# A change to a kernel

A Trainium2 kernel in raw Bass. Each change is traced through the code before it is run; then its result is given, and at the end why.

## The inputs

From the reference program:

~~~python
kernel_name = 'mk_gps_d2_gnn_r16_cf0e25'
~~~

The reference program's inputs, by name, type and shape:

~~~text
x: float32 [3125, 256]
src: int32 [100000]
dst: int32 [100000]
edge_weight: float32 [100000]
L0_gnn_eps: float32 [1]
L0_gnn_W1: float32 [256, 512]
L0_gnn_b1: float32 [512]
L0_gnn_W2: float32 [512, 256]
L0_gnn_b2: float32 [256]
L0_gnn_gamma: float32 [256]
L0_gnn_beta: float32 [256]
L0_mix_t: float32 [4]
L0_mix_w_qkv: float32 [256, 384]
L0_mix_mem_kv: float32 [2, 4, 32, 4]
L0_mix_w_out: float32 [128, 256]
L0_mix_b_out: float32 [256]
L0_mix_g_out: float32 [256]
L0_mix_g_pre: float32 [256]
L0_ffn_Wg: float32 [8, 256]
L0_ffn_bg: float32 [8]
L0_ffn_W1: float32 [8, 1024, 256]
L0_ffn_b1: float32 [8, 1024]
L0_ffn_W2: float32 [8, 256, 1024]
L0_ffn_b2: float32 [8, 256]
L1_gnn_W1: float32 [256, 256]
L1_gnn_b1: float32 [256]
L1_gnn_W2: float32 [256, 256]
L1_gnn_b2: float32 [256]
L1_mix_w_qkv: float32 [1536, 256]
L1_mix_w_out: float32 [256, 512]
L1_mix_b_out: float32 [256]
L1_ffn_Wr: float32 [256, 8]
L1_ffn_W1s: float32 [256, 1024]
L1_ffn_b1s: float32 [1024]
L1_ffn_W2s: float32 [1024, 256]
L1_ffn_b2s: float32 [256]
L1_ffn_W1p: float32 [8, 256, 1024]
L1_ffn_b1p: float32 [8, 1024]
L1_ffn_W2p: float32 [8, 1024, 256]
L1_ffn_b2p: float32 [8, 256]
~~~

## The kernel

This version passes the check below. Parts that the changes do not touch are left out, as marked.

~~~python
from contextlib import ExitStack
import concourse.bass as bass
from concourse import mybir
F32 = mybir.dt.float32
I32 = mybir.dt.int32
BF16 = mybir.dt.bfloat16
F32R = mybir.dt.float32r
ALU = mybir.AluOpType
ACT = mybir.ActivationFunctionType
AX = mybir.AxisListType.X
AXY = mybir.AxisListType.XY
N = 3125
D = 256
T = 25
G = 7
NP = T * 128
LAST = N - (T - 1) * 128
EDGES = 100000
# ... lines 19 to 22 left out
WG = 13
FIRSTS = 784
WN = WG * 128
# ... lines 26 to 28 left out
NSLOT = 32
SURE = 2 * N // 256 + 1
TS = 256
# ... lines 32 to 51 left out
    def add(self, ins):
        self.n += 1
        ins.then_inc(self.sem, 1)
# ... lines 55 to 57 left out
def program(nc, ctx, a, out):
    at, sems = {}, {}
    def S(name):
        if name not in sems:
            sems[name] = ctx.enter_context(nc.semaphore(name))
        return sems[name]
# ... lines 64 to 71 left out
    DEG = dram("deg", (2 * WN,))
# ... lines 73 to 78 left out
    XT = sb("XT", [128, 2, NP])
# ... lines 80 to 85 left out
    DR = sb("DR", [128, NP])
    R1 = sb("R1", [128, 2, 8 * TS])
    SC = sb("SC", [128, 4, 512])
    CB = sb("CB", [128, 128 * 4 + 8 + 1 + 32 + WG + 128 + T + 2])
    ident, tri = CB[:, 0:128], CB[:, 128:256]
    mask32, mask64 = CB[:, 256:384], CB[:, 384:512]
    iota8, vmask, starts = CB[:, 512:520], CB[:, 520:521], CB[:, 521:553]
    w2h = CB[:, 553:553 + WG]
# ... lines 94 to 96 left out
    ones = sb("ones", [128, 128])
# ... lines 98 to 118 left out
    flagi = sb("flagi", [1, 1], I32)
# ... lines 120 to 126 left out
    B = [b[:, :] for b in bankt]
    h_all = H[:, :, :].rearrange("p c n -> p (c n)")
    x_all = X[:, :, :].rearrange("p t d -> p (t d)")
    r1_all = R1[:, :, :].rearrange("p a n -> p (a n)")
    sc_all = SC[:, :, :].rearrange("p a n -> p (a n)")
# ... lines 132 to 135 left out
    rowi = r1_all[:, 0:WN].bitcast(I32).rearrange("p (g n) -> p g n", g=WG)
    rowf = DR[:, 0:WN].rearrange("p (g n) -> p g n", g=WG)
    edges = h_all[:, 0:3 * WN].rearrange("p (g n k) -> p g n k", g=WG, k=3)
    edges_i = h_all[:, 0:3 * WN].bitcast(I32).rearrange("p (g n k) -> p g n k", g=WG, k=3)
    edst, esrc = edges_i[:, :, :, 0], edges_i[:, :, :, 1]
    wrel, wlo, eew = edges[:, :, :, 0], edges[:, :, :, 1], edges[:, :, :, 2]
    wok, whii = (t.rearrange("p (g n) -> p g n", g=WG) for t in (r1_all[:, 0:WN], wide_wb[:, 8540:8540 + WN]))
    wkey = wok
    wprod = [wide_wb[:, i:i + 128] for i in range(2944, 2944 + 2 * WN, 128)]
# ... lines 145 to 151 stand in the diff
    lo2, key2 = keys(DR, 1600), keys(DR, 0)
    PARTS = 3
    parts2 = [t[:, o:o + PARTS * n].bitcast(BF16).rearrange("p (w k two) -> p w k two", k=PARTS, two=2)
              for t, o, n in ((WB, 6400, 512), (r1_all, 2528, 512), (r1_all, 0, 512), (r1_all, 1536, WINDOWS - 1536))]
    left = [WB[:, 6400 + WINDOWS:6400 + WINDOWS + 512], h_all[:, 3 * WN:3 * WN + 512],
            WB[:, 6400 + WINDOWS:6400 + WINDOWS + 512], r1_all[:, 1853:2365]]
    iota16 = r1_all[:, 1764:1828].bitcast(BF16)
    slot16 = r1_all[:, 1828:1853].bitcast(BF16)
# ... lines 160 to 201 left out
                    zero[:, 0:T * UNCOVERED].rearrange("p (h d) -> p h d", d=UNCOVERED)).then_inc(S("fill"), 16)
    def sets_dve(e, c):
        e.memset(X[:, T - 1, :], 0.0).then_inc(S("set"), 1)
# ... lines 205 to 210 stand in the diff
    COUNTED = 7
    def windows_dve(e, c):
        e.wait_ge(S("first"), 16)
        e.tensor_copy(firstf, firsts).then_inc(S("set"), 1)
        e.wait_ge(S("set"), 5)
        for g in range(COUNTED):
            c.add(e.tensor_scalar(below[:, g, :], firstf, w2h[:, g:g + 1], None, ALU.is_lt, ALU.add, accum_out=cnt4[:, g:g + 1]))
        c.wait()
        c.add(e.tensor_scalar(row4[:, 0:COUNTED], cnt4[:, 0:COUNTED], 1.0, 0.0, ALU.subtract, ALU.max))
        e.wait_ge(S("mix0_act"), M0A_PLACES)
# ... lines 221 to 225 left out
    def windows_act(e):
        e.wait_ge(S("consts"), 16)
        e.wait_ge(S("set"), 5)
        for g in range(COUNTED, WG):
            e.activation(below[:, g, :], firstf, ACT.Sign, scale=-1.0, bias=w2h[:, g:g + 1],
                         accum_out=cnt4[:, g:g + 1]).then_inc(S("mix0_act"), 1)
    def begins_dve(e, c):
        e.wait_ge(S("drow"), 16 * WG)
        for g in range(WG):
            c.add(e.tensor_scalar(rowf[:, g, :], rowi[:, g, :], w2h[:, g:g + 1], None, ALU.is_lt, ALU.add, accum_out=beg4[:, g:g + 1]))
# ... lines 236 to 245 left out
        for g in range(WG):
            e.indirect_dma_start(h_all[:, 384 * g:384 * (g + 1)].bitcast(I32), None, a["edges"].rearrange("(r k) -> r k", k=3),
                                 bass.IndirectOffsetOnAxis(ap=beg4i[:, g:g + 1], axis=0)).then_inc(S("edges"), 16)
# ... lines 249 to 255 stand in the diff
        e.wait_ge(S("good"), 1)
        e.tensor_scalar(deg2, deg2, goodc, None, ALU.mult).then_inc(S("degrees"), 1)
# ... lines 258 to 264 stand in the diff
            c.add(place_dve(e, g))
        c.wait()
# ... lines 267 to 276 stand in the diff
        e.scalar_tensor_tensor(wlo, whii.bitcast(I32), -128.0, esrc, ALU.mult, ALU.add).then_inc(S("wkey"), 1)
    def tiles_dve(e, c):
        e.wait_ge(S("wkey"), 1)
# ... lines 280 to 286 stand in the diff
    def twice(v):
        return v.unsqueeze(2).to_broadcast([128, v.shape[1], 2])
    def fill_of(f):
        o = windows_of(f)
        return B[4 + f][:, 0:o.stop - o.start]
    def part_of(f):
        o = windows_of(f)
        return B[6 + f % 2][:, 0:o.stop - o.start]
    def turn_keys_pe(e, v, f, bank):
        for g in range(4 * f, min(4 * f + 4, WG)):
            m = e.transpose(B[bank][:, (g - 4 * f) * 128:(g - 4 * f + 1) * 128], v[:, g, :], ident)
        return m
    def places_pe(e):
        e.wait_ge(S("wkey"), 1)
        for f in range(FILLS):
            turn_keys_pe(e, wlo, f, 4 + f).then_inc(S("keyT"), 1)
    def keys_pe(e):
        e.wait_ge(S("wkey"), 2)
        for f in range(FILLS):
            e.wait_ge(S("lo16"), f + 1)
            turn_keys_pe(e, wkey, f, 4 + f).then_inc(S("keyT"), 1)
    def total_pe(e):
        e.wait_ge(S("set"), 4)
        e.wait_ge(S("inside"), 1)
# ... lines 311 to 327 stand in the diff
        if f < 2:
            e.wait_ge(S("key16"), f + 3)
        else:
            e.wait_ge(S("key16"), dve_step(f - 2, 0))
        turn_keys_pe(e, eew, f, 6 + f % 2).then_inc(S("keyT"), 1)
    def highs_act(e, f):
        e.wait_ge(S("keyT"), 2 * FILLS + f + 1)
        e.copy(parts2[f][:, :, 0, :], twice(part_of(f))).then_inc(S("lo16"), 1)
# ... lines 336 to 339 left out
    def rest_of(f):
        o = windows_of(f)
        return left[f][:, 0:o.stop - o.start]
    def first_rest_dve(e, f):
        e.wait_ge(S("lo16"), act_step(f, 0))
        e.tensor_tensor(rest_of(f), part_of(f), parts2[f][:, :, 0, 0], ALU.subtract).then_inc(S("key16"), 1)
    def mids_act(e, f):
        e.wait_ge(S("key16"), dve_step(f, 0))
        e.copy(parts2[f][:, :, 1, :], twice(rest_of(f))).then_inc(S("lo16"), 1)
    def second_rest_dve(e, f):
        e.wait_ge(S("lo16"), act_step(f, 1))
        e.tensor_tensor(rest_of(f), rest_of(f), parts2[f][:, :, 1, 0], ALU.subtract).then_inc(S("key16"), 1)
    def lows_act(e, f):
        e.wait_ge(S("key16"), dve_step(f, 1))
        e.copy(parts2[f][:, :, 2, :], twice(rest_of(f))).then_inc(S("lo16"), 1)
# ... lines 355 to 361 left out
    def add_pe(e, k, p, ready):
# ... lines 363 to 366 left out
        for j in range(n):
            for c in range(2):
                t = e.transpose(B[4 + p % 2][:, j * D + c * 128:j * D + (c + 1) * 128],
                                (XT, H)[k // 2][:, c, (t0 + j) * 128:(t0 + j + 1) * 128], ident)
# ... lines 371 to 380 left out
        ts = normed_tiles(k, g)
# ... lines 382 to 404 left out
    def norm_act(e, k, spare=None):
        for g in range(G):
# ... lines 407 to 411 left out
            for t in ts:
                e.activation(XN[:, t, :], X[:, t, :], ACT.Identity, scale=rstd[:, t:t + 1],
                             bias=nbias[:, t:t + 1]).then_inc(S("xn"), 1)
# ... lines 415 to 419 left out
    def turn_pe(e, k, g):
        ts = normed_tiles(k, g)
        for c in range(2):
# ... lines 423 to 425 left out
            for j, t in enumerate(ts):
                if c == 0:
                    e.wait_ge(S("xn"), T * k + t + 1)
                m = e.transpose(bk[:, j * 128:(j + 1) * 128], XN[:, t, c * 128:(c + 1) * 128], ident)
            m.then_inc(S("xT"), 1)
    BOTH = {1: (3, 4, 5, 6)}
    def turn_act(e, k, g):
        ts = normed_tiles(k, g)
        e.wait_ge(S("xT"), 2 * (G * k + g) + 1)
        e.copy(XT[:, 0, ts[0] * 128:(ts[-1] + 1) * 128], B[2 * g % 4][:, 0:len(ts) * 128]).then_inc(S("xt0"), 1)
        if g in BOTH.get(k, ()):
            e.wait_ge(S("xT"), 2 * (G * k + g) + 2)
            e.copy(XT[:, 1, ts[0] * 128:(ts[-1] + 1) * 128], B[(2 * g + 1) % 4][:, 0:len(ts) * 128]).then_inc(S("xt1"), 1)
    def turn_dve(e, k, g):
        if g in BOTH.get(k, ()):
            return
        ts = normed_tiles(k, g)
        e.wait_ge(S("xT"), 2 * (G * k + g) + 2)
        e.tensor_copy(XT[:, 1, ts[0] * 128:(ts[-1] + 1) * 128], B[(2 * g + 1) % 4][:, 0:len(ts) * 128]).then_inc(S("xt1"), 1)
    def scores_pe(e, k, g):
        e.wait_ge(S("xt0"), G * k + g + 1)
        e.wait_ge(S("xt1"), G * k + g + 1)
        for t in normed_tiles(k, g):
            for c in range(2):
                m = e.matmul(B[7][:, t * 8:t * 8 + 128].rearrange("p (r k) -> p r k", k=8), XT[:, c, t * 128:(t + 1) * 128],
# ... lines 451 to 454 left out
    def warm_pe(e, bank, n):
        for _ in range(n):
            e.matmul(B[bank][:, 0:128], ident, tri, start=True, stop=True)
    def norm_pe(e, k, ready=None):
        for g in range(G):
# ... lines 460 to 464 left out
            if ready is None:
                warm_pe(e, 7, 6)
# ... lines 467 to 496 left out
        def tile(self, i, k):
            o = self.base + k * self.space + (128 + k) * i
            return self.wide[:, o:o + 128 + (k == 2)]
# ... lines 500 to 585 left out
    def first_norm_act(e):
        for g in range(G):
# ... lines 588 to 592 left out
            for t in ts:
                e.activation(XN[:, t, :], X[:, t, :], ACT.Identity, scale=rstd[:, t:t + 1],
                             bias=nbias[:, t:t + 1]).then_inc(S("xn"), 1)
# ... lines 596 to 601 left out
    def first_products_act(e, t):
        e.wait_ge(S("mix0_dve"), M0V_RS + (t >= 12) + (t >= 20) + 1)
        e.wait_ge(S("qk"), t + 1)
        e.activation(sections[t // 22].qkv(t % 22), qk_bank(t)[:, 0:384].rearrange("p (k c) -> p k c", k=3), ACT.Copy,
                     scale=rs[:, t:t + 1]).then_inc(S("qkv"), 1)
# ... lines 607 to 612 left out
    def first_products_pe(e, g):
        if g == 0:
            e.wait_ge(S("mix0_dve"), M0V_W + 2)
        e.wait_ge(S("xt0"), g + 1)
        e.wait_ge(S("xt1"), g + 1)
        for t in tiles_of(g):
            if t >= 4:
                e.wait_ge(S("qkv"), t - 3)
            e.matmul(qk_bank(t)[:, 0:384], XT[:, 0, t * 128:(t + 1) * 128], gw[:, 0, :], start=True, stop=False)
            e.matmul(qk_bank(t)[:, 0:384], XT[:, 1, t * 128:(t + 1) * 128], gw[:, 1, :], start=False, stop=True).then_inc(S("qk"), 1)
    def mix0_pe(e):
        e.wait_ge(S("mix0_dve"), M0V_KMAX + 1)
        e.transpose(B[0][:, 0:128], km, ident).then_inc(S("mix0_pe"), 1)
        e.wait_ge(S("mix0_dve"), M0V_DIAG + 1)
        e.matmul(B[1][:, 0:128], ones[:, :], km, start=True, stop=True).then_inc(S("mix0_pe"), 1)
        warm_pe(e, 2, 24)
        total_pe(e)
        e.wait_ge(S("mix0_act"), M0A_MEM + 1)
        e.wait_ge(S("mix0_act"), M0A_KEXP + 4)
# ... lines 632 to 638 left out
        e.transpose(B[0][:, 0:128], km, ident).then_inc(S("mix0_pe"), 1)
        e.wait_ge(S("mix0_dve"), M0V_CTX + 1)
        e.matmul(B[1][:, 0:D], kb, wo0, start=True, stop=True).then_inc(S("mix0_pe"), 1)
        for j in range(G + 1):
            if j < G:
# ... lines 644 to 648 left out
                for k, t in enumerate(tiles_of(j)):
                    m = e.transpose(B[j % 2][:, k * 128:(k + 1) * 128], QT[t], ident)
# ... lines 651 to 658 left out
    def outs_pe(e, j):
        e.wait_ge(S("qt"), j + 1)
        if j == 1:
            e.wait_ge(S("key16"), 2)
# ... lines 663 to 671 left out
    def x_sum_act(e, tiles):
        for t in tiles:
            e.activation(X[:, t, :], X[:, t, :], ACT.Identity, scale=grow[:, t:t + 1], bias=nbias[:, t:t + 1]).then_inc(S("xsum"), 1)
    def mix0_act(e):
# ... lines 676 to 681 left out
        for i, (_, k, t0, n) in enumerate(groups):
            e.wait_ge(S("mix0_dve"), M0V_KSUB + i + 1)
            k = k[:, 0:full_of(t0, n), :]
            e.activation(k, k, ACT.Exp).then_inc(S("mix0_act"), 1)
        e.wait_ge(S("mix0_dve"), M0V_KSUB + 4)
        e.activation(KT[T - 1][0:LAST, 0:128], KT[T - 1][0:LAST, 0:128], ACT.Exp).then_inc(S("mix0_act"), 1)
        e.wait_ge(S("mix0_dve"), M0V_MEM + 1)
        e.activation(memkT[:, :], memkT[:, :], ACT.Exp).then_inc(S("mix0_act"), 1)
        x_sum_act(e, range(8, T))
        keys_act(e)
        for j in range(G + 1):
            if j < G:
# ... lines 694 to 697 left out
                e.copy(qt[j % 2][:, 0:n], B[j % 2][:, 0:n]).then_inc(S("qt"), 1)
# ... lines 699 to 701 left out
            for t in ts:
                e.wait_ge(S("ot"), min(t // 2 * 2 + 2, T))
                if t >= 4:
                    e.wait_ge(S("sq"), t - 3)
                e.activation(junk[t % 4], out_of(t), ACT.Square, accum_out=s2[:, t:t + 1]).then_inc(S("sq"), 1)
# ... lines 707 to 712 stand in the diff
                mids_act(e, j - 2)
            if j in (4, 5):
                lows_act(e, j - 4)
    def q_sub_dve(e, c, i):
# ... lines 717 to 722 left out
        e.tensor_tensor(gq, gq, m4.unsqueeze(3).to_broadcast([128, n, 4, 32]), ALU.subtract).then_inc(S("qsub"), 1)
# ... lines 724 to 742 left out
    def mix0_dve(e, c):
# ... lines 744 to 755 left out
        e.tensor_scalar(km, ident, k2[:, 0:1], None, ALU.mult).then_inc(S("mix0_dve"), 1)
# ... lines 757 to 761 left out
        for _, k, t0, n in groups:
            full = full_of(t0, n)
            e.tensor_tensor(k[:, 0:full, :], k[:, 0:full, :],
# ... lines 765 to 771 stand in the diff
        e.wait_ge(S("mix0_pe"), M0P_CTX + 1)
        c.add(e.reciprocal(k2[:, 1:2], B[2][:, 128:129]))
        c.wait()
# ... lines 775 to 777 left out
        e.tensor_copy(kb, B[0][:, 0:128]).then_inc(S("mix0_dve"), 1)
        keys_dve(e, c)
        e.wait_ge(S("mix0_pe"), M0P_CWO + 1)
# ... lines 781 to 787 stand in the diff
            o = slice(ts[0], ts[-1] + 1)
            e.wait_ge(S("root2"), j + 1)
            c.add(e.tensor_scalar(r2[:, o], r2[:, o], 1.0 / 16, 1e-12 / 16, ALU.mult, ALU.max))
# ... lines 791 to 820 left out
    hot_lo = [t[:, o:o + 512].bitcast(BF16).rearrange("p (t n) -> p t n", n=128) for t, o in ((sc_all, 1312), (sc_all, 0))]
    hot_key = [t[:, o:o + 800].bitcast(BF16).rearrange("p (t k n) -> p t k n", k=4, n=KEYS) for t, o in ((wb_, 0), (sc_all, 512))]
# ... lines 823 to 832 left out
    def hots_dve(e, n):
# ... lines 834 to 840 left out
        e.tensor_tensor(key, row(slot16, o), along(key2, o, KEYS), ALU.is_equal).then_inc(S("key1"), 1)
        e.tensor_tensor(by_two(hot_lo[s][:, 0:m, :]), row(iota16, o), along(lo2, o, 128), ALU.is_equal).then_inc(S("lo1"), 1)
# ... lines 843 to 870 left out
    def hots_act(e, n):
        for w in octets(n):
# ... lines 873 to 882 left out
            for i, (to, name) in enumerate(((CNT, "cev"), (AWB, "wev"))):
                e.copy(to[b % 2][:, :, 8 * j:8 * j + 8].rearrange("p h (q r) -> p q h r", r=2), bank[:, :, i]).then_inc(S(name), 1)
# ... lines 885 to 918 left out
    def sums_act(e, b):
# ... lines 920 to 922 left out
        e.copy(sums[b % 2], B[4 + b % 2][:, 0:D]).then_inc(S("sev"), 1)
    def turn_sums_pe(e, b):
        e.wait_ge(S("sev"), b + 1)
        for c in range(2):
            m = e.transpose(B[4 + b % 2][:, D + c * 128:D + (c + 1) * 128], sums[b % 2][:, c * 128:(c + 1) * 128], ident)
        m.then_inc(S("sT"), 1)
    def sums_dve(e, b):
        n = columns_of(b)
        to = XT[:, :, 128 * b:128 * b + n]
# ... lines 932 to 940 left out
    def layer1_pe(e, q, hc):
        o = pair_cols(q)
        w = o.stop - o.start
        if hc == 0:
# ... lines 945 to 947 left out
            else:
                e.wait_ge(S("w_late"), W_LATE)
                e.wait_ge(S("key16"), dve_step(FILLS - 1, 0))
        for c in range(2):
            m = e.matmul(B[6 + hc // 2][:, hc % 2 * 256:hc % 2 * 256 + w], w1[:, c, hc * 128:(hc + 1) * 128], XT[:, c, o],
# ... lines 953 to 964 left out
    def layer1_act(e, q, half):
        w = pair_cols(q).stop - pair_cols(q).start
        e.wait_ge(S("layT"), 3 * q + 1 + half)
        for hc in (2 * half, 2 * half + 1):
            e.activation(hidden[:, hc, 0:w], B[6 + hc // 2][:, hc % 2 * 256:hc % 2 * 256 + w], ACT.Relu,
                         bias=b1c[:, hc:hc + 1]).then_inc(S("lay"), 1)
    def layer2_act(e, q):
# ... lines 972 to 974 left out
        for c in range(2):
            e.activation(XT[:, c, o], B[6][:, c * 256:c * 256 + w], ACT.Identity, bias=b2c[:, c:c + 1]).then_inc(S("lay"), 1)
    def stats_dve(e, q):
        o = pair_cols(q)
        e.wait_ge(S("lay"), 6 * q + 6)
        for c in range(2):
            e.bn_stats(bst[:, c, q, :], XT[:, c, o.start:min(N, o.stop)]).then_inc(S("bst"), 1)
# ... lines 982 to 1001 left out
    def count_act(e):
        highs_act(e, 2)
        for b in range(T + 6):
            for i in range(8):
                if has_batch(b, i):
                    hots_act(e, 8 * b + i)
                if b == 0 and 1 <= i < 6:
                    if i == 1:
                        e.wait_ge(S("fold"), 2 * WG)
                    e.copy(xnh[:, fifth(i - 1)], xn_all[:, fifth(i - 1)]).then_inc(S("xnh"), 1)
# ... lines 1012 to 1025 left out
    def count_dve(e, d):
        e.tensor_scalar(scalec, epsc, goodc, 1.0, ALU.mult, ALU.add).then_inc(S("xts"), 1)
        for b in range(T + 6):
            for i in range(8):
                if has_batch(b, i) and (b or i):
                    hots_dve(e, 8 * b + i)
                if b == 0 and 3 <= i:
# ... lines 1033 to 1035 left out
                    e.tensor_tensor(xnl[:, fifth(i - 3)], xn_all[:, fifth(i - 3)], xnh[:, fifth(i - 3)].bitcast(F32), ALU.subtract).then_inc(S("xnl"), 1)
# ... lines 1037 to 1056 left out
        e.tensor_tensor(bsc[:, :, 2], bec, bsc[:, :, 1], ALU.subtract).then_inc(S("bscale"), 1)
        e.wait_ge(S("bscale"), 1)
        for j in range(SHARED_BANDS):
            h = XT[:, 1, fives(j)]
# ... lines 1061 to 1064 left out
    def count_pool(e):
        e.wait_ge(S("good"), 2)
        good = e.value_load(flagi[0:1, 0:1], min_val=0, max_val=1)
        with e.If(good):
            e.sem_inc(S("gate"), 1)
            e.sem_inc(S("settled"), 1)
        with e.Else():
# ... lines 1072 to 1076 left out
            e.tensor_scalar(XT[:, :, :], XT[:, :, :], epsc, None, ALU.mult).then_inc(S("xts"), 1)
            e.wait_ge(S("xts"), 3)
            with e.Fori(0, EDGES) as i:
                s, d = ends(e, i)
                for c in range(2):
                    e.dma_start(XT[:, c, bass.ds(d, 1)], XD[bass.ds(s, 1), c * 128:(c + 1) * 128].rearrange("o p -> p o"),
# ... lines 1083 to 1090 left out
            with e.Fori(0, EDGES) as i:
# ... lines 1092 to 1125 left out
    def band_act(e, j):
        for c in range(1 if j < SHARED_BANDS else 2):
            h = XT[:, c, fives(j)]
            e.activation(h, h, ACT.Identity, scale=bsc[:, c, 0:1], bias=bsc[:, c, 2:3]).then_inc(S("hn"), 1)
# ... lines 1130 to 1149 left out
    def centre_dve(e, c):
# ... lines 1151 to 1157 left out
        for i in range(2):
            e.tensor_tensor(wkv4[:, i], wkv4[:, i], w16[:, i].unsqueeze(2).to_broadcast([128, 16, 64]),
                            ALU.subtract).then_inc(S("centred"), 1)
# ... lines 1161 to 1194 left out
    def route_act(e, L):
        r = routing[L]
        b8, c25 = r.b8, r.c25
        yield
        if L:
            e.wait_ge(S("gdif"), 2)
            e.activation(b8[0], b8[0], ACT.Exp).then_inc(S("gexp"), 1)
            yield
        yield
        yield
        if L == 0:
            e.wait_ge(S("gdif"), 1)
            e.activation(c25[1], c25[1], ACT.Exp).then_inc(S("gexp"), 1)
        yield
        yield
        if L:
            yield
            yield
        e.wait_ge(S("rank"), 3 * L + 3)
        e.copy(r.probT, B[7][0:2 * T + 1, 384:512]).then_inc(S("probs"), 1)
        yield
        yield
        for n in range(LISTS):
            m = LISTS * L + n
            e.wait_ge(S("eqh"), m + 1)
            if n >= 2:
                e.wait_ge(S("listed"), m - 1)
            e.activation(r.val_of(n)[:, :, 64:128], r.eqh_of(n), ACT.Copy, scale=r.pcol).then_inc(S("valp"), 1)
            yield
    def route_pe(e, L):
        r = routing[L]
        yield
        if L:
            yield
        yield
        yield
        yield
        e.wait_ge(S("chosen"), 3 * L + 1)
        of = r.sel.rearrange("p t k -> p (t k)")
        e.matmul(B[4][:, 0:200], tri, of, start=True, stop=True).then_inc(S("rank"), 1)
        e.matmul(B[7][:, 0:200], ones[:, :], of, start=True, stop=True).then_inc(S("rank"), 1)
        yield
        if L:
            yield
            yield
        e.wait_ge(S("chosen"), 3 * L + 3)
        e.transpose(B[7][0:2 * T + 1, 384:512], r.probs, ident).then_inc(S("rank"), 1)
        yield
        yield
        for n in range(LISTS):
            yield
            m = LISTS * L + n
            e.wait_ge(S("one"), 2 * m + 2)
            e.wait_ge(S("valp"), m + 1)
            for i in range(PER):
                mm_ = e.matmul(B[4][:, 0:128], r.one_of(n)[:, i, :], r.val_of(n)[:, i, :],
                               start=(n == 0 and i == 0), stop=(n == LISTS - 1 and i == PER - 1))
            mm_.then_inc(S("listed"), 1)
        yield
    def route_dve(e, L, c):
# ... lines 1255 to 1272 left out
        else:
            c.add(e.tensor_reduce(c25[0], gate, AX, ALU.max))
            c.wait()
            e.tensor_tensor(S8, gate, c25[0].unsqueeze(2).to_broadcast([128, T, 8]), ALU.subtract).then_inc(S("gdif"), 1)
# ... lines 1277 to 1302 left out
        if L == 0:
            e.tensor_tensor(c25[1], m2, m1, ALU.subtract).then_inc(S("gdif"), 1)
# ... lines 1305 to 1377 left out
        for n in range(LISTS):
# ... lines 1379 to 1383 left out
            e.tensor_tensor(by_two(eqh), row(r.from1, o), along(r.hi2, o, 64), ALU.is_equal).then_inc(S("eqh"), 1)
            e.tensor_tensor(by_two(r.one_of(n)), row(r.count16, o), along(r.lo2, o, 128), ALU.is_equal).then_inc(S("one"), 1)
# ... lines 1386 to 1434 left out
    xh_, xl_ = scr[:, 0:2 * TS], scr[:, 2 * TS:4 * TS]
# ... lines 1436 to 1438 left out
    SHARED = NSLOT
# ... lines 1440 to 1508 left out
    def parts_act(e, L, half, u, pieces=(0, 1)):
        h, _, b = wdst[half][ring(L, u)]
        last = last_tile(u - 2) if u >= 2 else None
        name = S(f"w{half + 1}h")
        for k in pieces:
            e.wait_ge(S(f"raw{half}{k}"), 16 * (u + 1))
            if k == 0 and last is not None:
                if half == 0:
                    e.wait_ge(S("h1"), 4 * last + 4)
                    e.wait_ge(S("act1"), 4 * last + 4)
                else:
                    e.wait_ge(S("yd"), last + 1)
            e.copy(h[:, k * HID:(k + 1) * HID], wraw[half][k][:, 0:HID]).then_inc(name, 1)
        if 1 not in pieces:
            return
        e.copy(b, wraw[half][1][:, HID:]).then_inc(name, 1)
    def first_act(e, L, f, u, w):
        b = wdst[0][ring(L, u)][2]
        e.wait_ge(S("w1h"), 3 * u + 3)
        for hp in range(4):
            st = stage_of(L, hp)
            e.wait_ge(S("h1"), 4 * f + hp + 1)
            if f:
                e.wait_ge(S("hh"), 8 * (f - 1) + 2 * hp + 2)
            for q in range(2):
                hc = 2 * hp + q
                m = e.activation(st[:, q * w:(q + 1) * w], B[hp][:, q * TS:q * TS + w], gfun[L], bias=b[:, hc:hc + 1])
            m.then_inc(S("act1"), 1)
    def scale_act(e, L, i):
# ... lines 1538 to 1541 left out
        for q in range(2):
            e.activation(ob[:, q, :], ob[:, q, :], ACT.Copy, scale=slot_p[:, 2 * i + q:2 * i + q + 1]).then_inc(S("obs"), 1)
    def slots_act(e, L):
        turned_act(e, L, 0)
        parts_act(e, L, 0, use_of(L, 1))
        for i in range(NSLOT):
            f, u = tile_of(L, i), use_of(L, i)
            def run():
                first_act(e, L, f, u, TS)
                if i + 1 < NSLOT:
                    turned_act(e, L, i + 1)
                parts_act(e, L, 1, u)
                if i + 2 < NSLOT:
                    parts_act(e, L, 0, use_of(L, i + 2))
            def skip():
                owed(e, "act1", 4 * f, 4)
                owed(e, "w2h", 3 * u, 3)
# ... lines 1559 to 1568 left out
    def parts_dve(e, L, half, u):
        h, l, _ = wdst[half][ring(L, u)]
        for k in range(2):
            o = slice(k * HID, (k + 1) * HID)
            e.wait_ge(S(f"w{half + 1}h"), 3 * u + k + 1)
            e.tensor_tensor(l[:, o], wraw[half][k][:, 0:HID], h[:, o].bitcast(F32), ALU.subtract).then_inc(S(f"w{half + 1}l"), 1)
    def halves_dve(e, src, f, w):
        if f:
            e.wait_ge(S("h1"), 4 * f)
        e.tensor_copy(xh_[:, 0:2 * w], src).then_inc(S("xs"), 1)
        e.wait_ge(S("xs"), 2 * f + 1)
        e.tensor_tensor(xl_[:, 0:2 * w], src, xh_[:, 0:2 * w].bitcast(F32), ALU.subtract).then_inc(S("xs"), 1)
    def turned_act(e, L, i):
# ... lines 1582 to 1585 left out
        e.copy(xh_, B[4]).then_inc(S("xs"), 1)
    def turned_dve(e, L, i):
        e.wait_ge(S("xs"), 2 * tile_of(L, i) + 1)
        e.tensor_tensor(xl_, B[4], xh_.bitcast(F32), ALU.subtract).then_inc(S("xs"), 1)
    def first_dve(e, L, f, w):
# ... lines 1591 to 1593 left out
        for hp in range(4):
# ... lines 1595 to 1599 left out
            e.tensor_tensor(hl[:, o], st, hh[:, o].bitcast(F32), ALU.subtract).then_inc(S("hh"), 1)
    def second_dve(e, L, i):
# ... lines 1602 to 1604 left out
        e.wait_ge(S("w2h"), 3 * use_of(L, i) + 3)
# ... lines 1606 to 1609 left out
    def slots_dve(e, L, c):
        turned_dve(e, L, 0)
        parts_dve(e, L, 0, use_of(L, 1))
        for i in range(NSLOT):
            f = tile_of(L, i)
            def run():
                first_dve(e, L, f, TS)
                if i + 1 < NSLOT:
                    turned_dve(e, L, i + 1)
                parts_dve(e, L, 1, use_of(L, i))
                if i + 2 < NSLOT:
                    parts_dve(e, L, 0, use_of(L, i + 2))
# ... lines 1622 to 1638 left out
    def first_pe(e, L, f, u, w):
# ... lines 1640 to 1642 left out
        for hp in range(4):
            if f:
                e.wait_ge(S("act1"), 4 * (f - 1) + hp + 1)
            for q in range(2):
                hc = 2 * hp + q
                for c in range(2):
                    for n, (p, x) in enumerate(((wh, xh_), (wh, xl_), (wl, xh_))):
                        m = e.matmul(B[hp][:, q * TS:q * TS + w], p[:, c * HID + hc * 128:c * HID + (hc + 1) * 128],
                                     x[:, c * w:(c + 1) * w], start=(c == 0 and n == 0), stop=(c == 1 and n == 2))
            m.then_inc(S("h1"), 1)
    def second_pe(e, L, f, u, w):
        hh, hl = hid_of(L, f)
        wh, wl, _ = wdst[1][ring(L, u)]
        e.wait_ge(S("hh"), 8 * f + 8)
        e.wait_ge(S("w2l"), 2 * u + 2)
        if f >= 2:
            e.wait_ge(S("yd"), f - 1)
        bk = B[5 + f % 2]
        for s in range(w // 128):
            for hc in range(8):
                for n, (x, p) in enumerate(((hh, wh), (hh, wl), (hl, wh))):
                    m = e.matmul(bk[:, s * D:(s + 1) * D], x[:, hc * w + s * 128:hc * w + (s + 1) * 128],
                                 p[:, hc * D:(hc + 1) * D], start=(hc == 0 and n == 0), stop=(hc == 7 and n == 2))
        m.then_inc(S("y2"), 1)
    def turned_pe(e, L, i):
# ... lines 1668 to 1672 left out
        for q in range(2):
            for c in range(2):
                m = e.transpose(B[4][:, c * TS + q * 128:c * TS + (q + 1) * 128],
                                yb[:, q * D + c * 128:q * D + (c + 1) * 128], ident)
        m.then_inc(S("xg"), 1)
    def slots_pe(e, L):
        turned_pe(e, L, 0)
        for i in range(NSLOT):
            f, u = tile_of(L, i), use_of(L, i)
            def run():
                first_pe(e, L, f, u, TS)
# ... lines 1684 to 1690 left out
            if i == 0 and L:
                second_pe(e, L, NSLOT + SHT - 1, SHARED, 128)
            if i == 0 and L == 0:
                warm_pe(e, 5, 10)
# ... lines 1695 to 1697 left out
    def out_pe(e, L, i):
        f, u = tile_of(L, i), use_of(L, i)
        if_used(e, L, i, lambda: second_pe(e, L, f, u, TS), lambda: owed(e, "y2", f, 1))
# ... lines 1701 to 1761 left out
    def shared_w(i):
        return TS if i < SHT - 1 else 128
    def shared_x(i):
        return XT[:, :, i * TS:i * TS + shared_w(i)]
    def shared_dve(e, i):
        f, w = NSLOT + i, shared_w(i)
# ... lines 1768 to 1770 left out
        if i == 0:
            e.wait_ge(S("w2h"), 3 * SHARED + 3)
# ... lines 1773 to 1776 left out
    def shared_sp(e, i):
        n = shared_w(i) // 128
# ... lines 1779 to 1783 left out
    def wait_out(e):
        for i in range(SHT - 4, SHT):
            e.wait_ge(S(f"sp{4 + i % 4}"), out_landed(i))
# ... lines 1787 to 1799 stand in the diff
    def fetch_sp(e):
        wait_all_added(e, 0)
        for g in range(len(BACK) - 1):
# ... lines 1803 to 1829 left out
    def key_weights_act(e):
        e.wait_ge(S("centred"), 2)
        for c in range(2):
            e.copy(kvh[:, c], wkv[:, c]).then_inc(S("high1"), 1)
    def key_weights_dve(e):
        for i in range(2):
            e.wait_ge(S("high1"), 0 + i + 1)
            e.tensor_tensor(kvl[:, i], wkv[:, i], kvh[:, i].bitcast(F32), ALU.subtract).then_inc(S("low1"), 1)
    def split_act(e, g):
        e.wait_ge(S("xt0"), 2 * G + g + 1)
        e.wait_ge(S("xt1"), 2 * G + g + 1)
        for c in range(2):
            e.copy(xth[:, c, cols_of(g)], XT[:, c, cols_of(g)]).then_inc(S("high1"), 1)
    def split_dve(e, g):
        for k in range(2):
            e.wait_ge(S("high1"), 2 + 2 * g + k + 1)
            e.tensor_tensor(xtl[:, k, cols_of(g)], XT[:, k, cols_of(g)], xth[:, k, cols_of(g)].bitcast(F32),
                            ALU.subtract).then_inc(S("low1"), 1)
    def mix1_act(e):
        for t in range(T + 2):
# ... lines 1850 to 1858 left out
            for c2, bk in enumerate((key_bank(t), value_bank(t))):
                e.wait_ge(S("kvm"), 2 * t + c2 + 1)
                e.activation(sq[:, c2 * 512:(c2 + 1) * 512], bk, ACT.Square).then_inc(S("kvsq"), 1)
            if t >= 4:
                e.wait_ge(S("dots"), t - 3)
            e.copy(kvbuf[t % 4][:, 512:1024], value_bank(t)).then_inc(S("vals"), 1)
# ... lines 1865 to 1915 left out
    def mix1_pe(e):
        e.wait_ge(S("xt0"), 3 * G)
        e.wait_ge(S("xt1"), 3 * G)
# ... lines 1919 to 1962 left out
        for t in range(T):
# ... lines 1964 to 1966 left out
            e.matmul(bk[:, 0:D], XT[:, 0, t * 128:(t + 1) * 128], mw[:, 0, :], start=True, stop=False)
            e.matmul(bk[:, 0:D], XT[:, 1, t * 128:(t + 1) * 128], mw[:, 1, :], start=False, stop=True).then_inc(S("mixed_pe"), 1)
# ... lines 1969 to 1975 left out
    def conv_source(k):
        return (XT, H)[k]
# ... lines 1978 to 1996 left out
    def project_act(e, k):
        e.wait_ge(S("dinv"), 1)
        for t in range(T):
            e.wait_ge(S("proj"), T * k + t + 1)
            e.activation(highs[t], project_bank(k, t)[:, 0:D], ACT.Copy, scale=dcol[:, t:t + 1]).then_inc(S("highs"), 1)
    def project_low(e, k, t):
# ... lines 2003 to 2005 left out
        e.scalar_tensor_tensor(lows[t], project_bank(k, t)[:, 0:D], dcol[:, t:t + 1], highs[t].bitcast(F32),
                               ALU.mult, ALU.subtract).then_inc(S("lows"), 1)
# ... lines 2008 to 2032 left out
    def own_edges_pool(e, k):
        for n in range(NW):
# ... lines 2035 to 2041 left out
            e.tensor_tensor(block, block, ident[:, a0 - 128 * st:a1 - 128 * st], ALU.add).then_inc(S("own"), 1)
    def weight_high(e, m):
# ... lines 2044 to 2048 left out
        e.copy(split_w(m)[0], RAW[m % PR]).then_inc(S("whigh"), 1)
    def weight_low(e, m):
        e.wait_ge(S("whigh"), m + 1)
        ah, al = split_w(m)
        e.tensor_tensor(al, RAW[m % PR], ah.bitcast(F32), ALU.subtract).then_inc(S("wlow"), 1)
# ... lines 2054 to 2111 left out
                if k and band:
                    last_norm_pe(e, band - 1, st)
    def biases_dve(e, c):
        c.add(e.tensor_scalar(b9[:, 0, :], gb1, 0.9, None, ALU.mult))
        c.add(e.tensor_scalar(b9[:, 1, :], gb2, 0.9, None, ALU.mult))
        c.add(e.memset(H[:, :, PB * PW:NP], 0.0))
        c.wait()
    ADD_BANKS, TURN_BANKS = (4, 5), (6, 5)
    def staged(t):
        g = next(g for g in range(G) if t in normed_tiles(3, g))
        j = t - BANDS[g]
        if g == G - 1:
            return XN[:, t, :]
        o = 256 + (768 if g % 2 else 0) + j * D
        return wb_[:, o:o + D]
# ... lines 2127 to 2132 left out
    def last_add_pe(e, g):
        ts = normed_tiles(3, g)
        e.wait_ge(S("conv"), 2 * PB + 2 * (g + 1))
        if g:
            e.wait_ge(S("xadd"), PAIRS + g)
            e.wait_ge(S("xt1"), G * 3 + g)
        for j, t in enumerate(ts):
            for c in range(2):
                o = j % 2 * D + c * 128
                m = e.transpose(B[ADD_BANKS[j // 2]][:, o:o + 128], H[:, c, t * 128:(t + 1) * 128], ident)
        m.then_inc(S("addT"), 1)
    def last_turn_pe(e, g):
        ts = normed_tiles(3, g)
        e.wait_ge(S("xn"), T * 3 + ts[-1] + 1)
        e.wait_ge(S("xadd"), PAIRS + g + 1)
        if g:
            e.wait_ge(S("xt0"), G * 3 + g)
        for c in range(2):
            for j, t in enumerate(ts):
                m = e.transpose(B[TURN_BANKS[c]][:, j * 128:(j + 1) * 128], staged(t)[:, c * 128:(c + 1) * 128], ident)
            m.then_inc(S("xT"), 1)
    def last_scores_pe(e, g):
        e.wait_ge(S("xt0"), G * 3 + g + 1)
        e.wait_ge(S("xt1"), G * 3 + g + 1)
        for t in normed_tiles(3, g):
            for c in range(2):
                m = e.matmul(B[7][:, t * 8:t * 8 + 8], XT[:, c, t * 128:(t + 1) * 128], wg[1][:, c, :],
# ... lines 2160 to 2162 left out
    def last_norm_pe(e, g, st):
        if st == 5:
            last_add_pe(e, g)
        if st == 19:
            last_turn_pe(e, g)
        if st == 23:
            last_scores_pe(e, g)
    def last_add_dve(e, g):
        t0, n = BANDS[g], len(normed_tiles(3, g))
        e.wait_ge(S("addT"), PAIRS + g + 1)
        e.tensor_tensor(X[:, t0:t0 + 2, :], X[:, t0:t0 + 2, :],
                        B[ADD_BANKS[0]].rearrange("p (t d) -> p t d", d=D), ALU.add).then_inc(S("norm"), 1)
        e.tensor_tensor(X[:, t0 + 2:t0 + n, :], X[:, t0 + 2:t0 + n, :],
                        B[ADD_BANKS[1]][:, 0:(n - 2) * D].rearrange("p (t d) -> p t d", d=D), ALU.add).then_inc(S("xadd"), 1)
# ... lines 2177 to 2186 left out
        ts = normed_tiles(3, g)
# ... lines 2188 to 2194 left out
    def last_scales_dve(e, g):
        ts = normed_tiles(3, g)
        o = slice(ts[0], ts[-1] + 1)
        e.wait_ge(S("std"), G * 3 + g + 1)
        e.reciprocal(rstd[:, o], rstd[:, o]).then_inc(S("norm"), 1)
        e.wait_ge(S("norm"), last_done(g + 1))
        e.scalar_tensor_tensor(nbias[:, o], mv[:, o, 0], -1.0, rstd[:, o], ALU.mult, ALU.mult).then_inc(S("nb"), 1)
    def last_turn_dve(e, g):
        ts = normed_tiles(3, g)
        e.wait_ge(S("xT"), 2 * (G * 3 + g) + 2)
        e.tensor_copy(XT[:, 1, ts[0] * 128:(ts[-1] + 1) * 128], B[TURN_BANKS[1]][:, 0:len(ts) * 128]).then_inc(S("xt1"), 1)
    def last_norm_dve(e, g, st):
        if st == 6:
            last_add_dve(e, g)
        if 8 <= st < 8 + len(normed_tiles(3, g)):
            last_statistics_dve(e, g, st - 8)
        if st == 12:
            last_moments_dve(e, g)
        if st == 14:
            last_scales_dve(e, g)
        if st == 20:
            last_turn_dve(e, g)
    def last_root_act(e, g):
        ts = normed_tiles(3, g)
        o = slice(ts[0], ts[-1] + 1)
        e.wait_ge(S("var"), G * 3 + g + 1)
        e.sqrt(rstd[:, o], rstd[:, o]).then_inc(S("std"), 1)
    def last_rows_act(e, g, j):
        t = BANDS[g] + j
        if j == 0:
            e.wait_ge(S("nb"), G * 3 + g + 1)
            if g >= 2:
                e.wait_ge(S("xT"), 2 * (G * 3 + g - 1))
                e.wait_ge(S("xd_out"), 160 + 16 * (g - 1))
        e.activation(staged(t), X[:, t, :], ACT.Identity, scale=rstd[:, t:t + 1],
                     bias=nbias[:, t:t + 1]).then_inc(S("xn"), 1)
    def last_turn_act(e, g):
        ts = normed_tiles(3, g)
        e.wait_ge(S("xT"), 2 * (G * 3 + g) + 1)
        e.copy(XT[:, 0, ts[0] * 128:(ts[-1] + 1) * 128], B[TURN_BANKS[0]][:, 0:len(ts) * 128]).then_inc(S("xt0"), 1)
    def last_norm_act(e, g, st):
        if st == 13:
            last_root_act(e, g)
        if 15 <= st < 15 + len(normed_tiles(3, g)):
            last_rows_act(e, g, st - 15)
        if st == 20:
            last_turn_act(e, g)
    def last_rows_sp(e, g):
        ts = normed_tiles(3, g)
# ... lines 2244 to 2254 left out
    def sp_program(e):
# ... lines 2256 to 2277 left out
        load_sp(e, 1, 0, SHARED, None)
        load_sp(e, 1, 1, SHARED, None)
        last_rows_sp(e, G - 1)
        between(e, iter(()), lambda i: None, lambda: begin_sp(e, 1), lambda i: shared_sp(e, i))
# ... lines 2282 to 2284 left out
    def act_program(e):
# ... lines 2286 to 2288 left out
        mix0_act(e)
# ... lines 2290 to 2292 left out
        finish(route_act(e, 0))
        parts_act(e, 0, 0, 0)
# ... lines 2295 to 2298 left out
        norm_act(e, 2, lambda g: split_act(e, 0) if g == G - 1 else None)
        mix1_act(e)
        project_act(e, 0)
# ... lines 2302 to 2320 stand in the diff
        degrees_pool(e)
        count_pool(e)
        e.wait_ge(S("xd_out"), 160)
# ... lines 2324 to 2328 left out
        between(e, iter(()), lambda i: None, lambda: gather_pool(e, 1, 0), lambda i: None)
        slots_pool(e, 1, lambda: wait_out(e))
    def dve_program(e):
# ... lines 2332 to 2339 left out
        parts_dve(e, 0, 0, 0)
# ... lines 2341 to 2343 left out
        norm_dve(e, 2, x_back(e), lambda g: split_dve(e, 0) if g == G - 1 else None)
        mix1_dve(e, c)
        conv_dve(e, 0, c)
# ... lines 2347 to 2366 stand in the diff
        slots_dve(e, 1, c)
    def pe_program(e):
        first_norm_pe(e)
        mix0_pe(e)
        count_pe(e)
        e.wait_ge(S("wev"), OCTETS)
        warm_pe(e, 0, 18)
        norm_pe(e, 1, h_scaled(e))
        warm_pe(e, 6, 26)
        finish(route_pe(e, 0))
        warm_pe(e, 6, 50)
        slots_pe(e, 0)
        warm_pe(e, 7, 50)
        norm_pe(e, 2)
        mix1_pe(e)
        conv_pe(e, 0)
# ... lines 2383 to 2402 stand in the diff
    def _(e):
        sp_program(e)
    @block.scalar
# ... lines 2406 to 2416 left out
def _layout(i):
# ... lines 2418 to 2432 left out
    dst = flat(f["dst"], NP + np.arange(EP - EDGES))
    src = flat(f["src"], np.full(EP - EDGES, NP - 1))
    ew = flat(f["edge_weight"], np.zeros(EP - EDGES))
    consts = np.concatenate([
        np.eye(128), k[:, None] < k[None, :], k[:, None] // 32 == k[None, :] // 32, k[:, None] // 64 == k[None, :] // 64,
        np.broadcast_to(np.arange(8), (128, 8)), (k < LAST)[:, None],
        np.broadcast_to(np.arange(NSLOT) * TS, (128, NSLOT)), np.where(window < WINDOWS, 2 * window, -10000) - 0.5,
# ... lines 2440 to 2477 left out
~~~

## The check

Each version is built for the chip and then run in the instruction-level simulator with its race detector on. The run must end, and the outputs must be finite and agree with the reference within bounds. A version can fail by a data race, a semaphore race, a deadlock, NaN or inf, wrong values, a read of memory that it has not written, or a refusal by the build. The simulator fills memory that was never written with NaN and refuses most reads of bytes that still belong to an earlier tile. The race detector takes semaphore waits and drains, with what follows from them, as order. Queue order serves between TensorE's matmuls and transposes, except in the row-tile case below; on another engine it does not order a compute instruction's write after an earlier compute instruction's read, whatever the distance. It also counts as data races, when nothing orders them, two engines on one PSUM bank and 32-partition quadrant, reads included; two matmuls from different row tiles of one tiling mode into one bank and quadrant; and two Pool instructions in which different Q7 cores both read or both write the same 16 partitions, the cores being counted from each operand's start partition. A wait on an engine's compute instruction covers its earlier compute instructions. Most reads of SBUF or PSUM bytes last written under another tensor's name are refused, padding included.

## Change 1, to the kernel above

~~~diff
--- before.py
+++ after.py
@@ -145,7 +145,8 @@
     pick = small[:, 0:92]
     cnt4, row4, beg4 = (pick[:, i * WG:(i + 1) * WG] for i in range(3))
     row4i, beg4i = (pick[:, i * WG:(i + 1) * WG].bitcast(I32) for i in (3, 4))
-    inside, goodc = pick[:, 65:66], pick[:, 66:67]
+    inside, goodc, middle = pick[:, 65:66], pick[:, 66:67], pick[:, 67:68]
+    ALL_INSIDE = float(2 * EDGES - 128 * WN)
     deg2 = small[:, 970:970 + 2 * WG].rearrange("p (g r) -> p g r", r=2)
     def keys(t, o):
         return t[:, o:o + WINDOWS].bitcast(BF16).rearrange("p (w two) -> p w two", two=2)
@@ -205,6 +206,7 @@
         e.memset(zero, 0.0).then_inc(S("set"), 1)
         e.memset(memvT[:, 128:129], 1.0).then_inc(S("set"), 1)
         e.memset(ones[:, :], 1.0).then_inc(S("set"), 1)
+        c.add(e.memset(middle, -1.5))
         e.wait_ge(S("consts"), 16)
         c.add(e.tensor_copy(iota16, iota))
         c.add(e.tensor_scalar(slot16, iota[:, 0:2 * T], 1.0, None, ALU.add))
@@ -249,7 +251,7 @@
     def weights_dve(e):
         for g in range(WG):
             for r in range(2):
-                e.scalar_tensor_tensor(wprod[2 * g + r], wrel[:, g, :], r - 0.5, eew[:, g, :], ALU.is_equal, ALU.mult,
+                e.scalar_tensor_tensor(wprod[2 * g + r], wrel[:, g, :], r + 1.0, eew[:, g, :], ALU.is_equal, ALU.mult,
                                        accum_out=deg2[:, g, r:r + 1]).then_inc(S("fold"), 1)
     def degrees_pool(e):
         e.wait_ge(S("fold"), 2 * WG)
@@ -258,7 +260,7 @@
         e.wait_ge(S("degrees"), 1)
         e.dma_start(DEG.rearrange("(g p r) -> p g r", g=WG, r=2), deg2).then_inc(S("deg_out"), 16)
     def place_dve(e, g):
-        return e.tensor_scalar(wrel[:, g, :], edst[:, g, :], w2h[:, g:g + 1], 1.0, ALU.subtract, ALU.subtract)
+        return e.tensor_scalar(wrel[:, g, :], edst[:, g, :], w2h[:, g:g + 1], -0.5, ALU.subtract, ALU.subtract)
     def places_dve(e, c):
         e.wait_ge(S("edges"), 16 * WG)
         for g in range(WG - 1):
@@ -267,10 +269,10 @@
         place_dve(e, WG - 1).then_inc(S("mix0_dve"), 1)
     def places_act(e):
         e.wait_ge(S("mix0_dve"), M0V_REL + 1)
-        e.activation(wok, wrel, ACT.Square).then_inc(S("mix0_act"), 1)
-    def inside_dve(e):
+        e.activation(wok, wrel, ACT.Square, bias=middle).then_inc(S("mix0_act"), 1)
         e.wait_ge(S("mix0_act"), M0A_PLACES + 1)
-        e.tensor_scalar(wok, wok, 0.25, None, ALU.is_le, ALU.add, accum_out=inside).then_inc(S("inside"), 1)
+        e.activation(sc_all[:, 0:WN], r1_all[:, 0:WN], ACT.Sign, scale=-1.0, bias=ones[:, 0:1],
+                     accum_out=inside).then_inc(S("inside"), 1)
     def places_in_tiles_dve(e, c):
         c.add(e.tensor_scalar(whii.bitcast(I32), esrc, 7, None, ALU.logical_shift_right))
         c.wait()
@@ -280,7 +282,8 @@
         c.add(e.scalar_tensor_tensor(whii, whii.bitcast(I32), 2.0, wrel, ALU.mult, ALU.add))
     def keys_dve(e, c):
         c.wait()
-        e.scalar_tensor_tensor(wkey, whii, 1.5, wok, ALU.add, ALU.mult).then_inc(S("wkey"), 1)
+        e.wait_ge(S("inside"), 1)
+        e.scalar_tensor_tensor(wkey, wok, 0.25, whii, ALU.is_le, ALU.mult).then_inc(S("wkey"), 1)
     FILLS = 4
     def windows_of(f):
         return slice(512 * f, min(512 * f + 512, WINDOWS))
@@ -311,17 +314,17 @@
         e.matmul(B[3][:, 0:1], ones[:, :], inside, start=True, stop=True).then_inc(S("total"), 1)
     def good_dve(e):
         e.wait_ge(S("total"), 1)
-        e.tensor_scalar(goodc, B[3][:, 0:1], float(EDGES), None, ALU.is_equal).then_inc(S("good"), 1)
-        e.tensor_scalar(flagi[0:1, 0:1], B[3][0:1, 0:1], float(EDGES), None, ALU.is_equal).then_inc(S("good"), 1)
+        e.tensor_scalar(goodc, B[3][:, 0:1], ALL_INSIDE, None, ALU.is_equal).then_inc(S("good"), 1)
+        e.tensor_scalar(flagi[0:1, 0:1], B[3][0:1, 0:1], ALL_INSIDE, None, ALU.is_equal).then_inc(S("good"), 1)
     def keys_act(e):
         for f in range(FILLS):
             e.wait_ge(S("keyT"), f + 1)
             e.copy(lo2[:, windows_of(f), :], twice(fill_of(f))).then_inc(S("lo16"), 1)
-    def keys16_dve(e):
+    def keys16_act(e):
         e.wait_ge(S("good"), 1)
         for f in range(FILLS):
             e.wait_ge(S("keyT"), FILLS + f + 1)
-            e.tensor_scalar(key2[:, windows_of(f), :], twice(fill_of(f)), goodc, None, ALU.mult).then_inc(S("key16"), 1)
+            e.activation(key2[:, windows_of(f), :], twice(fill_of(f)), ACT.Copy, scale=goodc).then_inc(S("key16"), 1)
     def turn_weights_pe(e, f):
         if f == 0:
             e.wait_ge(S("edges"), 16 * WG)
@@ -707,6 +710,8 @@
             e.wait_ge(S("sq"), ts[-1] + 1)
             o = slice(ts[0], ts[-1] + 1)
             e.sqrt(r2[:, o], s2[:, o]).then_inc(S("root2"), 1)
+            if j == 1:
+                keys16_act(e)
             if j in (1, 2):
                 highs_act(e, j - 1)
             if j in (2, 3):
@@ -765,7 +770,6 @@
                             kb.unsqueeze(1).to_broadcast([128, full, 128]), ALU.subtract).then_inc(S("mix0_dve"), 1)
         e.tensor_tensor(KT[T - 1][0:LAST, 0:128], KT[T - 1][0:LAST, 0:128], kb[0:LAST, :], ALU.subtract).then_inc(S("mix0_dve"), 1)
         e.tensor_tensor(memkT[:, :], memkT[:, :], kb[0:4, :], ALU.subtract).then_inc(S("mix0_dve"), 1)
-        inside_dve(e)
         q_norm_dve(e, c, 0)
         places_in_tiles_dve(e, c)
         good_dve(e)
@@ -781,7 +785,6 @@
         e.scalar_tensor_tensor(cwo, B[1][:, 0:D], HEAD_SCALE, bout0, ALU.mult, ALU.add).then_inc(S("mix0_dve"), 1)
         q_norm_dve(e, c, 1)
         q_norm_dve(e, c, 2)
-        keys16_dve(e)
         weights_dve(e)
         for j in range(G):
             ts = tiles_of(j)
@@ -1787,13 +1790,15 @@
     def between(e, steps, tile, begin, second):
         for i in range(SHT):
             tile(i)
-            next(steps, None)
+            if i:
+                next(steps, None)
             if i == 10:
                 finish(steps)
                 begin()
             if i:
                 second(i - 1)
-            next(steps, None)
+            if i:
+                next(steps, None)
     def finish(steps):
         for _ in steps:
             pass
@@ -2302,19 +2307,20 @@
         conv_act(e, 0)
         project_act(e, 1)
         conv_act(e, 1)
-        last_root_act(e, G - 1)
-        for j in range(4):
-            last_rows_act(e, G - 1, j)
         parts_act(e, 1, 0, SHARED)
-        last_turn_act(e, G - 1)
-        parts_act(e, 1, 1, SHARED)
         def begin():
             e.wait_ge(S("slots"), 3)
             parts_act(e, 1, 0, use_of(1, 0))
-        steps = route_act(e, 1)
-        next(steps)
-        next(steps)
-        between(e, steps, lambda i: first_act(e, 1, NSLOT + i, SHARED, shared_w(i)), begin, lambda i: None)
+        def tile(i):
+            first_act(e, 1, NSLOT + i, SHARED, shared_w(i))
+            if i == 0:
+                last_root_act(e, G - 1)
+                parts_act(e, 1, 1, SHARED)
+                for j in range(4):
+                    last_rows_act(e, G - 1, j)
+            if i == 1:
+                last_turn_act(e, G - 1)
+        between(e, route_act(e, 1), tile, begin, lambda i: None)
         slots_act(e, 1)
     def pool_program(e):
         windows_pool(e)
@@ -2347,20 +2353,20 @@
         for t in range(T):
             project_low(e, 1, t)
         conv_dve(e, 1, c)
+        parts_dve(e, 1, 0, SHARED)
+        halves_dve(e, shared_x(0), NSLOT, TS)
         last_add_dve(e, G - 1)
         for j in range(4):
             last_statistics_dve(e, G - 1, j)
         last_moments_dve(e, G - 1)
-        last_scales_dve(e, G - 1)
-        parts_dve(e, 1, 0, SHARED)
-        halves_dve(e, shared_x(0), NSLOT, TS)
-        last_turn_dve(e, G - 1)
         steps = route_dve(e, 1, c)
-        next(steps)
-        next(steps)
-        parts_dve(e, 1, 1, SHARED)
         def tile(i):
             first_dve(e, 1, NSLOT + i, shared_w(i))
+            if i == 0:
+                last_scales_dve(e, G - 1)
+                parts_dve(e, 1, 1, SHARED)
+            if i == 1:
+                last_turn_dve(e, G - 1)
             if i + 1 < SHT:
                 halves_dve(e, shared_x(i + 1), NSLOT + i + 1, shared_w(i + 1))
         between(e, steps, tile, lambda: parts_dve(e, 1, 0, use_of(1, 0)), lambda i: shared_dve(e, i))
@@ -2383,20 +2389,20 @@
         for t in range(T):
             project_tile_pe(e, 1, t)
         conv_pe(e, 1)
+        warm_pe(e, 4, 14)
         last_add_pe(e, G - 1)
-        warm_pe(e, 6, 16)
-        last_turn_pe(e, G - 1)
-        warm_pe(e, 4, 12)
+        warm_pe(e, 6, 14)
         def tile(i):
             first_pe(e, 1, NSLOT + i, SHARED, shared_w(i))
             if i == 0:
+                warm_pe(e, 6, 8)
+            if i == 1:
+                last_turn_pe(e, G - 1)
+        def second(i):
+            second_pe(e, 1, NSLOT + i, SHARED, shared_w(i))
+            if i == 0:
                 last_scores_pe(e, G - 1)
-                warm_pe(e, 4, 10)
-        steps = route_pe(e, 1)
-        next(steps)
-        next(steps)
-        between(e, steps, tile, lambda: None,
-                lambda i: second_pe(e, 1, NSLOT + i, SHARED, shared_w(i)))
+        between(e, route_pe(e, 1), tile, lambda: None, second)
         slots_pe(e, 1)
     block = ctx.enter_context(nc.Block())
     @block.sync
~~~

### Trace

1. The hunks in order.
- `middle` = `pick` column 67, and the constant `ALL_INSIDE`.
- A memset of `middle` to -1.5 under `c.add`.
- `weights_dve` compares with `r + 1.0`. `place_dve` subtracts -0.5.
- `places_act` takes the bias `middle`. `inside_dve` becomes an ACT Sign into `sc_all[:, 0:WN]`, semaphore `inside`.
- `keys_dve` waits `inside` and uses `is_le` with mult. `good_dve` compares with `ALL_INSIDE`.
- `keys16_dve` becomes `keys16_act`, issued at j == 1.
- `inside_dve` and `keys16_dve` leave the DVE stream.
- `between` skips its steps at i = 0.
- ACT, DVE and PE rearrange the last group's normalisation (g = 6) around shared tiles 0 and 1: banks 4 to 7, semaphores `xT`, `xt0`, `xt1`, `hh`, `w2l`, `y2`, `yd`.

2. Arithmetic of the places. `w2h` is 2w - 0.5. The old `wrel` was edst - 2w - 0.5, that is -0.5 or 0.5 inside. The new one is edst - 2w + 0.5 + 0.5, that is 1 or 2. `r + 1.0` matches these for r = 0 and 1. Square with bias -1.5 gives 0.25 inside and at least 2.25 outside. Sign(1 - wok) is then +1 or -1, never 0.

3. The total. 128·WN = 128·1664 = 212992 entries. With all 100000 edges inside, the sum is 100000 - 112992 = -12992. `ALL_INSIDE` = 200000 - 212992 = -12992. Every partial sum is an exact fp32 integer, so the flag keeps its meaning.

4. The key. `whii` becomes 2·hi + 1 or 2·hi + 2. `(wok <= 0.25) * whii` gives the same value as the old `(whii + 1.5) * wok`. `wkey` is `wok`, written in place. The DVE write follows the ACT Sign's read through `e.wait_ge(S("inside"), 1)`.

5. Is `middle` ready for ACT? DVE issues the memset first; `places_dve` passes its `c` waits, and `place_dve(e, WG - 1).then_inc(S("mix0_dve"), 1)` comes later. ACT waits `M0V_REL + 1`, which covers it. Column 67 lies after `beg4i` (52 to 64), `inside` 65 and `goodc` 66. `ones[:, 0:1]` is covered by the same wait. Any user of columns from 68 or other temporaries is in left-out lines.

6. The Sign output takes 1664 of SC's 2048 columns. ACT waits for its own Square with `M0A_PLACES + 1` = 7 after the six increments of `windows_act`. The other mix0 users of SC are left out, and nothing printed conflicts. PE's `total_pe` waits `inside`, so the reader of the accumulator is ordered.

7. `keys16_act`: Copy with a [128, 1] scale is a form the code already uses. `good` >= 1 covers `goodc`. The first four `key16` increments now come from ACT. DVE's first later increment, in `first_rest_dve(0)`, waits for `highs_act(0)`, which follows `keys16_act` on ACT. The counts cannot mix. `hots_dve` reads `key2` after those `lo16` waits, which cover the earlier ACT writes.

8. Can the move deadlock? `outs_pe` at j = 1 waits `key16` >= 2. ACT supplies it at its j = 1, apparently after the squares of group 0, which need only the outs of group 0. The position of `turn_weights_pe(0)` in the PE stream is left out, so this stays open on an unseen line; the printed lines show no cycle.

9. `between`. Trip 0 takes no step; trip 1 takes two; a middle trip, i = 5, takes two; at i = 10 `finish` takes the rest; the last trip, i = 12, finds an empty iterator. The three engines no longer call `next(steps)` before it, so they stay aligned. `last_scores_pe` lands in `second(0)`, between the two steps of trip 1. The first route_pe steps only yield.

10. PE stream of the new order:
- before `between`: `last_add_pe` into banks 4 and 5;
- i = 0: `first_pe(f=32)` into banks 0 to 3, then a warm-up in bank 6;
- i = 1: `first_pe(f=33)`, then `last_turn_pe`, one yield step, then `second(0)`, which is `second_pe(f=32)` followed by `last_scores_pe`.

11. Banks of the last two. `TURN_BANKS` is (6, 5), so `last_turn_pe` writes channel half 0 to bank 6 and half 1 to bank 5. `second_pe` has `bk = B[5 + f % 2]`; with f = 32 that is bank 5. `s` runs over 0 and 1, so columns 0 to 511 are written on all 128 partitions. The reader of half 1 is `last_turn_dve`: `e.tensor_copy(XT[:, 1, ...], B[TURN_BANKS[1]][:, 0:len(ts) * 128])`, bank 5, then `xt1`.

12. Is that read ordered before `second_pe(32)`? Its waits are `hh` >= 8·32 + 8 = 264, `w2l` >= 2·32 + 2 = 66, and `yd` >= 31. On DVE, `hh` reaches 264 in `first_dve(f=32)` at i = 0. `w2l` reaches 66 in `parts_dve(e, 1, 1, SHARED)`, also at i = 0. `yd` >= 31 belongs to layer 0 tiles. `last_turn_dve` comes at i = 1, after `first_dve(f=33)`. None of the three waits reaches it.

13. Does another wait on PE close it? `last_turn_pe` waits `xn`, `xadd` and the previous group's `xt0`, all before its own transposes. The wait that covers the copy is `e.wait_ge(S("xt1"), G * 3 + g + 1)` in `last_scores_pe`, and it is now issued after `second_pe(32)`. In the old order the scores stood in trip 0, ahead of every shared `second_pe`. The printed `second_pe` is whole, with no hidden wait.

14. Consequence. PE runs from the transposes straight into 96 matmuls on bank 5, while DVE, released by `xT`, has to copy bank 5. The Trainium skill's PSUM page says that a TensorE write and a VectorE access to the same bank and quadrant collide, and that the hardware does not arbitrate. The copy may also pick up overwritten values, but the missing order comes first.

15. The other bank. `last_turn_act` reads bank 6. The next writer is `second_pe(f=33)` at i = 2, after `last_scores_pe` has waited `xt0`. That side is closed.

16. Weighing. The inside arithmetic holds and the `key16` move is ordered where it can be seen. The hidden place of `turn_weights_pe` leaves a small chance of deadlock. Bank 5 between `last_turn_dve` and `second_pe(32)` lacks order on every schedule, so the race detector is expected to report a PSUM data race.

Verdict before the run: it fails with a data race (chance of passing: 4 in 100).

### Result

The version failed with a data race.

~~~text
PsumBankConflict: PSUM bank conflict (core 0): DVE READ(bank5) and the earlier PE WRITE(bank5) both use PSUM bank 5, partitions 0-31, and nothing orders them: the earlier instruction is PE instruction #12750 and engine DVE is only synchronized with PE instructions through #12733.
Prior Instruction I-35026 :  PE Matmult out=[dt.float32@bank5_set:[[512, 128], [1, 256]]] in=[dt.float32r@R1_r0_57_set+3328:[[4096, 128], [1, 256]], dt.float32r@H_r0_49_set+3328:[[6400, 128], [1, 128]]] start_tensor_calc=False stop_tensor_calc=False tile_size=(128, 128) tile_position=(0, 0) 
Current Instruction I-17862 : DVE TensorCopy wait:S[xT]>=56 out=[dt.float32@XT_set+5888:[[6400, 128], [1, 512]]] in=[dt.float32@bank5_set:[[512, 128], [1, 512]]]  update:S[xt1]++1
~~~

## Trying a fix

Steps 11 to 13 found it: the DVE TensorCopy of `bank5`, waiting `xT` >= 56 and raising `xt1`, is `last_turn_dve`; PE #12750 is a matmul of `second_pe(32)`, past the #12733 that DVE has covered. PE must wait for `xt1` before that call.

~~~diff
--- before.py
+++ after.py
@@ -2400,7 +2400,7 @@
                 last_turn_pe(e, G - 1)
         def second(i):
-            second_pe(e, 1, NSLOT + i, SHARED, shared_w(i))
             if i == 0:
                 last_scores_pe(e, G - 1)
+            second_pe(e, 1, NSLOT + i, SHARED, shared_w(i))
         between(e, route_pe(e, 1), tile, lambda: None, second)
         slots_pe(e, 1)
~~~

`last_scores_pe` now waits for `xt0` and `xt1` >= 28 before `second_pe(32)` touches bank 5, and `second_pe(33)` stays behind it for bank 6. Both copies stand in trip 1 of ACT and DVE and need only PE work already issued, so no wait cycle appears. Counts are unchanged. The remaining risk is a later fault behind the first, in left-out route or buffer lines, such as a stale temporary or `middle`'s column; it is the smaller weight. Chance of passing: 82 in 100.

The patched version passed the check.

The run confirms that the patch cures the fault in the simulator; the patched version was not run on a chip. It also holds `second_pe(32)` for `xt0`, which bank 5 does not need, and so gives up its overlap with ACT's copy of bank 6 and its place ahead of the scores. The forecast's "need only PE work already issued" is false: before its copy, ACT also waits for the weight loads, `raw10` and `raw11`, in `parts_act`.

## Why change 1 failed

The deciding rule, from the message and the Trainium skill's PSUM page, is that two engines on one bank and quadrant need an order. By that page, where the two accesses overlap in time a chip raises `PSUM_COLLISION`, and colliding reads mostly return wrong data.

The trace in hindsight. The forecast before the change's run was right, by the right cause. Steps 10 to 13 decided it. Step 14 is false in its count: 2 row blocks by 8 by 3 is 48 matmuls, not 96, which does not touch the argument. Step 16 holds: the missing order does not depend on the schedule. An actual overlap in time on a chip was not run. Step 8 and part of steps 5 and 6 rested on left-out lines; the patched version keeps those edits, which settles for the simulator the doubts about `middle`, SC and the `key16` move.

To carry over. When a consumer that holds the wait for another engine's PSUM read is moved later in a TensorE stream, check every TensorE write now issued before it, transposes included, for the same bank and quadrant, computing `5 + f % 2` for the actual f, and look for another wait that covers the read.
